# A change to a kernel

A Trainium2 kernel in raw Bass. Each change is traced through the code before it is run; then its result is given, and at the end why.

## The inputs

From the reference program:

~~~python
kernel_name = 'mk_perceiver_d1_seqx_r2_0a805f'
~~~

The reference program's inputs, by name, type and shape:

~~~text
x: float32 [64, 32, 512]
ctx_768: float32 [64, 257, 384]
L0_xattn_w_q: float32 [512, 1024]
L0_xattn_w_k: float32 [384, 1024]
L0_xattn_w_v: float32 [384, 1024]
L0_xattn_w_o: float32 [1024, 512]
L0_xattn_b_o: float32 [512]
L0_attn_w_attn: float32 [512, 1536]
L0_attn_w_proj: float32 [512, 512]
L0_attn_decay_raw: float32 [16]
L0_ffn_w1: float32 [512, 2048]
L0_ffn_b1: float32 [2048]
L0_ffn_w2: float32 [2048, 512]
L0_ffn_b2: float32 [512]
~~~

## The kernel

This version passes the check below. Parts that the changes do not touch are left out, as marked.

~~~python
from contextlib import ExitStack
import concourse.bass as bass
from concourse import mybir
F32 = mybir.dt.float32
F32R = mybir.dt.float32r
F16 = mybir.dt.float16
BF16 = mybir.dt.bfloat16
ALU = mybir.AluOpType
ACT = mybir.ActivationFunctionType
AX = mybir.AxisListType.X
P = 128
BANK = 512
QUAD = 32
HI, LO = 0, 1
# ... lines 15 to 17 left out
B, T, C = 64, 32, 512
S, CC = 257, 384
HX, DX = 16, 64
HS, DS = 16, 32
F = 2048
ROWS = B * T
INNER = HX * DX
DMA = 16
class Room:
    def __init__(self, nc, name):
        self.nc, self.name, self.stack, self.used = nc, name, ExitStack(), []
# ... lines 29 to 32 left out
    def sb(self, name, shape, dt=F32, side=None):
        return self.stack.enter_context(self.nc.sbuf_tensor(f"{self.name}_{name}", shape, dt, side=side))
    def ring(self, name, n, shape, dt=F32):
        return [self.sb(f"{name}{i}", shape, dt) for i in range(n)]
    def banks(self, name, n):
        t = self.stack.enter_context(
            self.nc.psum_tensor(f"{self.name}_bank_{name}", [P, n, BANK], F32))
        return [t[:, i, :] for i in range(n)]
    def sems(self, *names):
        made = [self.nc.alloc_semaphore(name=f"{self.name}_{n}") for n in names]
        self.used += made
        return made
    def sem_ring(self, name, n):
        return self.sems(*[f"{name}{i}" for i in range(n)])
def f32(ap):
    return ap.bitcast(F32)
def three(a, b):
    return [(a(HI), b(HI)), (a(HI), b(LO)), (a(LO), b(HI))]
def accumulate(e, out, terms):
    last = len(terms) - 1
    for n, (lhsT, rhs) in enumerate(terms):
        made = e.matmul(out, lhsT, rhs, start=n == 0, stop=n == last)
    return made
# ... lines 56 to 61 left out
class Scaled:
    def __init__(self, room, ident, ident_ready, banks, moments, z=(), parts=None, side=None, first=()):
        self.ident, self.ident_ready, self.banks, self.moments = ident, ident_ready, banks, moments
        self.first = first
# ... lines 66 to 70 left out
        self.steps, self.rooted, self.chain, self.turned, self.hi, self.lo = room.sems(
# ... lines 72 to 78 left out
    def bank(self, i):
        return self.first[i][0] if i < len(self.first) else self.banks[i % len(self.banks)]
    def last_in_bank(self, i):
        if i < len(self.first):
            return None
        if i < len(self.first) + len(self.banks):
            return i % len(self.banks) if self.first else None
        return i - len(self.banks)
# ... lines 87 to 109 left out
    def scale(self, e, i, x):
        for j, (first, _) in enumerate(self.parts):
            if i == first:
                e.wait_ge(self.steps, 7 * (j + 1))
        if not self.place and i >= max(len(self.z), len(self.first)):
# ... lines 115 to 117 left out
    def turn(self, e, i):
        bank, z = self.bank(i), self.home(i)
# ... lines 120 to 122 left out
        if self.last_in_bank(i) is not None:
            e.wait_ge(self.lo, self.last_in_bank(i) + 1)
        for k in range(C // P):
            made = e.transpose(bank[:, k * P:(k + 1) * P], z[:, k * P:(k + 1) * P], self.ident[:])
        made.then_inc(self.turned, 1)
    def high(self, e, i, zt, row):
        bank = self.bank(i).rearrange("p (k r) -> p k r", k=C // P)
        e.wait_ge(self.turned, i + 1)
        e.activation(zt[:, HI, :, row:row + P], bank, ACT.Copy).then_inc(self.hi, 1)
    def low(self, e, i, zt, row):
        bank = self.bank(i).rearrange("p (k r) -> p k r", k=C // P)
        e.wait_ge(self.hi, i + 1)
        e.tensor_tensor(zt[:, LO, :, row:row + P], bank, f32(zt[:, HI, :, row:row + P]),
                        ALU.subtract).then_inc(self.lo, 1)
class FirstRows:
    def __init__(self, nc, stack, ident, ident_ready, moments):
        room = stack.enter_context(Room(nc, "p4a"))
        self.group, self.early = 256, 4
        with ExitStack() as later:
            self.m = [later.enter_context(nc.sbuf_tensor(f"p5_m{i}", [P, C], F32)) for i in range(4)]
            self.rest = [later.enter_context(nc.sbuf_tensor(f"p5_rest{i}", [P, C], F16)) for i in range(4)]
            self.v = [later.enter_context(nc.sbuf_tensor(f"p5_v{i}", [P, C], BF16)) for i in range(4)]
        self.zts = room.ring("zt", 2, [P, 2, C // P, self.group], F32R)
        with ExitStack() as later:
# ... lines 147 to 157 stand in the diff
        self.early = 4
        self.w1 = room.sb("w1", [P, 2, C // P, C], F32R, side="right")
        self.zt = room.sb("zt", [P, 2, C // P, self.early * P], F32R, side="right")
        self.norm = Scaled(room, ident, ident_ready, [], moments, parts=[(0, self.early), (self.early, ROWS // P)],
                           side="right")
        self.w_in, = room.sems("w_in")
        self.late_in = room.sem_ring("late_in", 3)
def cross_attention(nc, kept, stack, ident, ident_ready, x_rows, w_q, w_k, w_v, w_o, b_o, ctx_dram, q_dram, o_dram,
                    x1_dram, moments, w_attn, w_proj, w_1, w_2, ffn_dram):
    G = 512
    NR, NQ, KT, NM = G // P, ROWS // G, C // P, INNER // P
    GB = 8
    GR = GB * T
    KC = CC // P
    SP = S // P
    HT = P // T
    NQD = P // QUAD
    NT = HX // HT
    NG = B // GB
# ... lines 177 to 179 left out
    KO, NX = INNER // P, GR // P
    EARLY = 6
    with Room(nc, "p2") as room:
        def carve(within, name, shape, dt=F32):
            return within.enter_context(nc.sbuf_tensor(f"p2_{name}", shape, dt))
        with ExitStack() as first:
            wq = carve(first, "wq", [P, 2, KT, INNER], F32R)
            zts = [carve(first, f"zt{i}", [P, 2, KT, G], F32R) for i in range(2)]
            xs = [carve(first, f"x{i}", [P, C])[:] for i in range(4)]
            raw = [carve(first, f"raw{i}", [P, INNER])[:] for i in range(3)]
            wkr = carve(first, "wk_raw", [P, KC, INNER])
        with ExitStack() as second:
            qo = carve(second, "qo", [P, 2, KC, GB, HX, T], F32R)
        wattn = carve(kept, "wattn", [P, 2, KT, 3 * C], F32R)
        with ExitStack() as later:
            w2_at_proj = [carve(later, f"w2_at_proj{i}", [P, 2, C], F32R) for i in range(4)]
        wproj = carve(stack, "wproj", [P, 2, KT, C], F32R)
        ahead = FirstRows(nc, stack, ident, ident_ready, moments)
        ahead.w2 = w2_at_proj
        third = room.stack
        x1s = [carve(third, f"x1_{i}", [P, C]) for i in range(3)]
        carve(third, "gap", [P, 432])
        with ExitStack() as second:
            raw.append(carve(second, "raw3", [P, INNER])[:])
        with ExitStack() as second:
            wk = carve(second, "wk", [P, 2, NM, CC], F32R)
        wo_early = carve(third, "wo_early", [P, 2, EARLY, C], F32R)
        with ExitStack() as second:
# ... lines 208 to 213 left out
            with ExitStack() as boundaries:
# ... lines 215 to 218 left out
        wo_late = carve(third, "wo_late", [P, 2, KO - EARLY, C], F32R)
        o_early, o_late = (carve(third, f"o_in{i}", [P, KO, GR]) for i in range(2))
        os_early, bias = carve(third, "o0", [P, 2, KO, GR], F32R), carve(third, "bias", [P, C])
        carve(third, "rest", [P, 384])
        with ExitStack() as second:
            wv = carve(second, "wv", [P, KC, HX, 2, DX], F32R)
        os_late = carve(third, "o1", [P, 2, KO, GR], F32R)
# ... lines 226 to 232 left out
        NQB = len(quads)
# ... lines 234 to 237 left out
            "p (h r) -> p h r", h=2)]
        plain = [probs_all[:, i * 2 * GR:(i + 1) * 2 * GR] for i in range(2)]
        x1_stats = room.ring("x1_stats", 2, [P, 6])
        small = room.ring("small", 4, [P, 4])
        x_stats = room.ring("x_stats", 2, [P, 6])
        x_moments = room.sb("x_moments", [P, ROWS // P, 2])
# ... lines 244 to 250 stand in the diff
        PROBT, TURN, MIX = NS, NS + 1, NS + 2
        def edge_bank(g, j):
            at = j % NE
            if at < NS:
                return b_score[(g * GB * NT + at) % NS]
            return (b_probt, b_turn, *b_mix)[at - NS]
        def probs_bank(b, half):
            if half == 1 and b % GB == 0:
                return b_mix[KC - 1]
            if half == 1 and b % GB == GB - 1:
                return b_score[(b * NT + 2) % NS]
# ... lines 262 to 267 left out
        b_out = [*b_mix, b_score[2]]
        b_x1 = [edge_bank(NG, j) for j in range(3)]
        b_wk = [b_probt, b_turn]
        ready, = room.sems("exp_ready")
        norm = Scaled(room, ident, ident_ready, b_score[0:2], x_moments, z=z,
                      parts=[(0, NR // 2), (NR // 2, NR), *((g * NR, (g + 1) * NR) for g in range(1, NQ))],
                      first=[(b_score[0], z[0]), (b_score[1], z[1]), (b_probt, z[2]),
                             (b_turn, blocks_in[:].rearrange("p i k c -> p (i k c)")[:, 0:C])])
        ahead.norm.banks = [b_turn]
        x_in, raw_in, q_out = (room.sem_ring(n, k) for n, k in (("x_in", 4), ("raw_in", 4), ("q_out", 3)))
        x_seen, wk_in, wq_hi, wq_pool, wq_dve, wv_hi, wv_lo = room.sems(
            "x_seen", "wk_in", "wq_hi", "wq_pool", "wq_dve", "wv_hi", "wv_lo")
        wk_turned, wk_hi, wk_lo = room.sems("wk_turned", "wk_hi", "wk_lo")
        projected, copied, lowered = room.sems("projected", "copied", "lowered")
        none_set, odds_got, odds_turned, odds_out = room.sems("none_set", "odds_got", "odds_turned", "odds_out")
        ctx_got, q_got, o_gone = (room.sem_ring(n, k) for n, k in (("ctx_got", 2), ("q_got", NQB), ("o_gone", 2)))
        blocks_got, = room.sems("blocks_got")
        odd_got, shifted, turned, ctxt_hi, ctxt_lo, ctx_hi, ctx_lo = room.sems(
            "odd_got", "shifted", "turned", "ctxt_hi", "ctxt_lo", "ctx_hi", "ctx_lo")
        scored, topped, exped, inverted, normal = room.sems(
            "scored", "topped", "exped", "inverted", "normal")
        probs_turned, probt_hi, probt_lo, mixed, out_hi, out_lo = room.sems(
            "probs_turned", "probt_hi", "probt_lo", "mixed", "out_hi", "out_lo")
        queried, qo_hi, qo_lo, qo_mid, qo_pool, valued, o_half, o_whole = room.sems(
            "queried", "qo_hi", "qo_lo", "qo_mid", "qo_pool", "valued", "o_half", "o_whole")
        w_in, o_got, x1_got, x1_gone = (room.sem_ring(n, k) for n, k in (
            ("w_in", 4), ("o_got", 2), ("x1_got", 3), ("x1_gone", 3)))
        bias_in, w_hi, w_lo, os_hi, os_lo, os_pool, put, biased, added, x1_seen = room.sems(
            "bias_in", "w_hi", "w_lo", "os_hi", "os_lo", "os_pool", "put", "biased", "added", "x1_seen")
        ffn_in, ffn_hi, ffn_lo, ffn_out = room.sems("ffn_in", "ffn_hi", "ffn_lo", "ffn_out")
        boundary, steps = [], []
        for g in range(NG + 1):
            uses, order = [], []
            for kind, t in (("o", 0), ("o", 1), ("q", 0), ("q", 1), ("o", 2), ("q", 2), ("o", 3), ("q", 3)):
# ... lines 302 to 304 left out
                elif kind == "q" and g < NG:
# ... lines 306 to 309 left out
        UNITS, ASIDE = 2 * KC, 2
# ... lines 311 to 322 left out
        def after_boundary(e, g, bank):
            bank_is_free(e, [u for j, u in enumerate(boundary[g]) if j % NE == bank][-1])
        def before_boundary(e, g, j):
            if j >= NE:
                bank_is_free(e, boundary[g][j - NE])
            elif j < 2 and g == 0:
                e.wait_ge(norm.lo, NQ * NR)
            elif j == 2 and g == 0:
                e.wait_ge(lowered, NQ * NM)
# ... lines 332 to 335 left out
            elif j == PROBT and g == 0:
                e.wait_ge(wk_lo, NM)
            elif j == PROBT:
                e.wait_ge(probt_lo, 2 * g * GB)
            elif g == 0:
                e.wait_ge(lowered, NQ * NM - 4 + j - MIX + 1)
            else:
                e.wait_ge(out_lo, KC * (g * GB - 1) + j - MIX + 1)
# ... lines 344 to 347 left out
        blocks = [([head_rows(k // 2 * 4 + k % 2 + i) for i in (0, 2)], wo(k)) for k in range(KO)]
        for c in range(3):
            cols = slice(c * C, (c + 1) * C)
# ... lines 351 to 365 left out
        def later(g):
# ... lines 367 to 369 left out
        def outs_are_split(e, g):
            if g == 0:
                e.wait_ge(os_pool, KO // 4)
            e.wait_ge(os_lo, KO // 2 * (g + 1) - KO // 4)
        def load_block(e, k):
            if k == 0:
                e.wait_ge(queried, UNITS * NT * NG)
            if last_user(k) is not None:
                e.wait_ge(w_lo, last_user(k) + 1)
# ... lines 379 to 381 left out
        def high_block(e, k):
            e.wait_ge(w_in[buffer(k)], DMA * pieces(k))
            e.activation(blocks[k][1][:, HI], w_raw[buffer(k)][:], ACT.Copy).then_inc(w_hi, 1)
        def low_block(e, k):
            e.wait_ge(w_hi, k + 1)
            e.tensor_tensor(blocks[k][1][:, LO], w_raw[buffer(k)][:], f32(blocks[k][1][:, HI]),
                            ALU.subtract).then_inc(w_lo, 1)
        def load_out(e, g):
            if g >= 2:
                outs_are_split(e, g - 2)
            if g == NG - 1:
                for i in range(2):
                    e.wait_ge(o_gone[i], DMA * NG * NT // 2)
# ... lines 395 to 403 left out
        def low_out(e, g, i, done):
            e.wait_ge(os_hi, KO // 2 * g + i + 1)
            two = slice(2 * i, 2 * i + 2)
            e.tensor_tensor(os_[g % 2][:, LO, two, :], o_in[g % 2][:, two, :], f32(os_[g % 2][:, HI, two, :]),
                            ALU.subtract).then_inc(done, 1)
# ... lines 409 to 419 left out
        def sync(e):
# ... lines 421 to 426 left out
            def store_query(n, g, m):
                rows, cols = slice(m * P, (m + 1) * P), slice(g * G, (g + 1) * G)
                e.wait_ge(copied, n + 1)
                e.dma_start(q_dram[HI, rows, cols], f32(q_hi[n % 3])).then_inc(q_out[n % 3], DMA)
                e.wait_ge(lowered, n + 1)
                e.dma_start(q_dram[LO, rows, cols], f32(q_lo[n % 3])).then_inc(q_out[n % 3], DMA)
# ... lines 433 to 444 left out
            def load_odd(b):
                if b >= 1:
                    e.wait_ge(shifted, b)
                e.dma_start(odd_in[:], ctx_dram[b, KEYS:S, :].to_broadcast([P, CC])).then_inc(odd_got, DMA)
            def load_queries(g, t):
                tile, cols = quads[t % NQB], slice(g * GR, (g + 1) * GR)
                if t == 0:
                    for i in range(3):
                        e.wait_ge(q_out[i], 2 * DMA * len(range(i, (g * GR // G + 1) * NM, 3)))
                    if g > 0:
                        e.wait_ge(queried, UNITS * NT * g)
                elif t == NQB:
                    e.wait_ge(queried, UNITS * (g * NT + 1))
# ... lines 458 to 462 left out
            def load_ffn_block(j):
                if j % PER_GROUP == 0:
                    e.wait_ge(queried, UNITS * NT * (j // PER_GROUP + 1))
# ... lines 466 to 550 left out
            e.wait_ge(valued, 2 * NT * NG)
            e.wait_ge(o_gone[0], DMA * NG * NT // 2)
            load_out(e, 1)
            load_rows(0)
            e.dma_start(bias[:], b_o[None, :].to_broadcast([P, C])).then_inc(bias_in, DMA)
            load_rows(1)
            for g in range(NG):
# ... lines 558 to 561 left out
                for n in range(g * NX, (g + 1) * NX):
# ... lines 563 to 566 left out
                    if n in loaded_at:
                        i = loaded_at[n]
                        e.wait_ge(x1_gone[i % 3], DMA * (i // 3 + 1))
                        if i >= 3:
                            e.wait_ge(ahead.norm.chain, i - 2)
                        e.dma_start(ahead.xs[i % 3][:], x1_dram[i * P:(i + 1) * P, :]).then_inc(ahead.x_in[i % 3], DMA)
        def gpsimd(e):
# ... lines 574 to 579 left out
            def split_query(g, t):
                n = g * NT + t
                hi, lo = (qo[:, s, 1, :, 4 * t:4 * t + 3:2, :].rearrange("p b h t -> p h b t") for s in (HI, LO))
# ... lines 583 to 586 left out
                e.tensor_tensor(lo, whole, f32(hi), ALU.subtract).then_inc(qo_pool, 1)
# ... lines 588 to 643 left out
            for n in range(NG * NX):
                e.wait_ge(x1_got[n % 3], DMA * (n // 3 + 1))
                e.tensor_tensor(x1s[n % 3][:], x1s[n % 3][:], bias[:], ALU.add).then_inc(biased, 1)
                if n in scaled_at_tile:
                    i = scaled_at_tile[n]
                    e.wait_ge(ahead.x_in[i % 3], DMA * (i // 3 + 1))
                    ahead.norm.scale(e, i, ahead.xs[i % 3][:])
        def tensor(e):
            def project(g, m):
                n, zt = g * NM + m, zts[g % 2]
                if n >= 4:
                    e.wait_ge(lowered, n - 3)
                accumulate(e, b_out[n % 4], [t for k in range(KT) for t in three(
                    lambda h, k=k: wq[:, h, k, m * P:(m + 1) * P],
                    lambda h, k=k: zt[:, h, k, :])]).then_inc(projected, 1)
# ... lines 659 to 680 left out
            def turn_odds():
                e.wait_ge(odds_got, (1 + KC) * DMA)
                e.wait_ge(wk_lo, NM)
# ... lines 684 to 707 left out
            def turn_probs(b, half):
                bank = probs_bank(b, half)
# ... lines 710 to 721 left out
            def mix(b, m):
                i, cols = b % 2, slice(m * P, (m + 1) * P)
# ... lines 724 to 733 left out
            def add_values(g, t, i, side, ks, bank):
                h, cols = 4 * t + 2 * i + side, slice(side * GR, (side + 1) * GR)
# ... lines 736 to 746 left out
            def project_values(g, t, j):
# ... lines 748 to 758 left out
                for u, (tile, i, bank) in enumerate(two):
# ... lines 760 to 762 left out
                    add_values(g, tile, i, 1, range(KC), bank).then_inc(valued, 1)
            def project_queries(g, t, j):
# ... lines 765 to 767 left out
                for m in range(KC):
                    cols = slice(m * P, (m + 1) * P)
# ... lines 770 to 772 left out
                    for i in range(2):
                        part = slice(i * GR, (i + 1) * GR)
                        for n, (a, b) in enumerate(((HI, HI), (HI, LO), (LO, HI))):
                            first = e.matmul(even[:, part], wk[top, a, 2 * t + i, cols], tile[top, b, i, :],
                                             start=n == 0, stop=n == 2)
                            second = e.matmul(odds[:, part], wk[low, a, 2 * t + i, cols], tile[low, b, i, :],
                                              start=n == 0, stop=n == 2)
                    first.then_inc(queried, 1)
                    second.then_inc(queried, 1)
# ... lines 782 to 785 left out
            e.wait_ge(norm.lo, NR)
            project_first()
            for g in range(NQ):
                if g > 0:
                    e.wait_ge(norm.lo, NR * (g + 1))
                for m in range(4 if g == 0 else 0, NM):
# ... lines 792 to 798 left out
            for g in range(NG + 1):
# ... lines 800 to 804 left out
                if g == NG:
                    break
                for b in range(g * GB, (g + 1) * GB):
                    first, second, last = b == g * GB, b == g * GB + 1, b == (g + 1) * GB - 1
# ... lines 809 to 811 left out
                    elif not first:
# ... lines 813 to 818 left out
                    if not first:
                        mix(b - 1, 0)
                        turn_probs(b, 0)
                        mix(b - 1, 1)
                    if last:
                        turn_probs(b, 1)
                    if not first:
                        mix(b - 1, 2)
                    if last:
                        for m in range(KC):
                            mix(b, m)
            e.wait_ge(w_lo, KO)
            for g in range(NG):
                outs_are_split(e, g)
                for n in range(g * NX, (g + 1) * NX):
                    if n >= 3:
                        e.wait_ge(added, n - 2)
                    else:
                        after_boundary(e, NG, n)
                    rows = slice((n % NX) * P, (n % NX + 1) * P)
                    accumulate(e, b_x1[n % 3], [t for k in range(KO) for t in three(
                        lambda h, k=k: os_[g % 2][:, h, k, rows],
                        lambda h, k=k: wo(k)[:, h, :])]).then_inc(put, 1)
                    if n in turned_at_tile:
# ... lines 843 to 848 stand in the diff
                e.activation(wq[:, HI, k, :], raw[k], ACT.Copy).then_inc(wq_hi, 1)
            def high_value_weights(k):
                e.wait_ge(raw_in[k], 2 * DMA)
                e.activation(wv[:, k, :, HI, :], raw[k].rearrange("p (h d) -> p h d", d=DX),
                             ACT.Copy).then_inc(wv_hi, 1)
            def high_turned(b, part):
                if part == 0 and b == 0:
# ... lines 856 to 862 left out
            def high_context(b):
                if b >= 2:
                    e.wait_ge(mixed, KC * (b - 1))
                if b == 0:
                    for i in range(3):
                        e.wait_ge(q_out[i], 2 * DMA * len(range(i, NQ * NM, 3)))
                e.wait_ge(shifted, b + 1)
                e.activation(ctx[b % 2][:, HI], ctx_in[b % 2][:], ACT.Copy).then_inc(ctx_hi, 1)
            def exponent(b, tile):
# ... lines 872 to 879 left out
                e.activation(probs[n % 6], b_score[n % NS][:, 0:S], ACT.Exp, bias=small[n % 4][:, 0:1],
                             accum_out=small[n % 4][:, 1:2]).then_inc(exped, 1)
            def high_probs(b, half):
                if half == 0 and b >= 2:
                    e.wait_ge(mixed, KC * (b - 1))
                if half == 0 and b % GB == 0:
                    e.wait_ge(queried, UNITS * NT * (b // GB + 1))
# ... lines 887 to 889 left out
            def high_mix(b, m):
                e.wait_ge(mixed, KC * b + m + 1)
                e.activation(qo[:, HI, m, b % GB, :, :].rearrange("p h t -> p (h t)"), b_mix[m],
# ... lines 893 to 901 left out
            def high_query(g, t, j):
                if g > 0:
                    e.wait_ge(valued, ((g - 1) * NT + t + 1) * 2)
                for u in range(UNITS):
                    n, m, side = (g * NT + t) * UNITS + u, u // 2, u % 2
                    bank = edge_bank(g, j + u)
                    e.wait_ge(queried, n + 1)
                    if on_pool(n):
                        if g * NT + t >= 2:
                            e.wait_ge(qo_pool, g * NT + t - 1)
                        e.activation(plain[t % 2], bank, ACT.Copy).then_inc(qo_hi, 1)
                    else:
                        e.activation(
                            qo[:, HI, m, :, 4 * t + side:4 * t + side + 3:2, :].rearrange(
                                "p b h t -> p h b t"),
                            bank.rearrange("p (h b t) -> p h b t", h=2, b=GB), ACT.Copy).then_inc(qo_hi, 1)
# ... lines 918 to 928 left out
            for g in range(NQ):
                for m in range(NM):
# ... lines 931 to 937 left out
                    e.activation(q_hi[n % 3], b_out[n % 4], ACT.Copy).then_inc(copied, 1)
# ... lines 939 to 960 left out
            for g in range(NG + 1):
# ... lines 962 to 973 left out
                for b in range(g * GB, (g + 1) * GB):
                    first, second, last = b == g * GB, b == g * GB + 1, b == (g + 1) * GB - 1
# ... lines 976 to 1018 left out
        def vector(e):
# ... lines 1020 to 1057 left out
            def low_probs(b, half):
# ... lines 1059 to 1061 left out
                hi, lo = (probt[b % 2][:, s, :, half * 2 * P:(half + 1) * 2 * P] for s in (HI, LO))
                e.tensor_tensor(lo, probs_bank(b, half).rearrange("p (s r) -> p s r", s=SP), f32(hi),
                                ALU.subtract).then_inc(probt_lo, 1)
            def low_mix(b, m):
                e.wait_ge(out_hi, KC * b + m + 1)
                hi, lo = (qo[:, s, m, b % GB, :, :].rearrange("p h t -> p (h t)") for s in (HI, LO))
# ... lines 1068 to 1075 left out
            def low_query(g, t, j):
                for u in range(UNITS):
                    n, m, side = (g * NT + t) * UNITS + u, u // 2, u % 2
# ... lines 1079 to 1081 left out
                    hi, lo = (qo[:, s, m, :, 4 * t + side:4 * t + side + 3:2, :].rearrange(
# ... lines 1083 to 1101 left out
            for g in range(NQ):
                for m in range(NM):
# ... lines 1104 to 1114 left out
                    e.tensor_tensor(q_lo[n % 3], b_out[n % 4], f32(q_hi[n % 3]), ALU.subtract).then_inc(lowered, 1)
# ... lines 1116 to 1131 left out
            for g in range(NG + 1):
# ... lines 1133 to 1144 left out
                for b in range(g * GB, (g + 1) * GB):
                    first, second, last = b == g * GB, b == g * GB + 1, b == (g + 1) * GB - 1
# ... lines 1147 to 1191 left out
            for g in range(NG):
# ... lines 1193 to 1210 left out
                for k in later(g):
# ... lines 1212 to 1218 left out
        return wattn, wproj, ahead, x1_gone, [s for s in room.used if s not in x1_gone]
def last_stages(nc, ahead, after, x1_dram, x1_gone, wattn, wproj, decay_raw, ffn_dram, x2_dram, x2_moments,
                b_1, b1, fixed_values, b_2, out_rows, ended):
    G = ahead.group
    NR, NT, KT = G // P, ROWS // P, C // P
    NB = P // T
    HG = P // DS
    NM = HS // HG
    SCALE = 1.0 / float(DS) ** 0.5
    parts = [slice(j * QUAD, (j + 1) * QUAD) for j in range(NB)]
    GF = 512
    NRF, NG, KF = GF // P, ROWS // GF, F // P
    NF = NG * KF
# ... lines 1232 to 1239 left out
    with Room(nc, "p4") as room:
        def over(within, name, shape, dt=F32):
            return within.enter_context(nc.sbuf_tensor(f"p5_{name}", shape, dt))
        zts, xs, x_in, norm = ahead.zts, ahead.xs, ahead.x_in, ahead.norm
        ys = room.ring("y", 3, [P, C])
        w_raw = room.sb("w_raw", [P, C])
        qts, kts, pieces, ht, w2 = [], [], [], [], []
        for name, tiles in (("q", qts), ("k", kts)):
            with ExitStack() as later:
                pieces += [over(later, f"pieces_{name}{i}", [P, 2, GF]) for i in range(2)]
            with ExitStack() as later:
                ht += [over(later, f"ht_{name}{i}", [P, 2, GF], F32R) for i in range(2)]
            tiles.append(room.sb(f"{name}0", [P, 2, NM, G], F32R))
            with ExitStack() as later:
                w2 += [over(later, f"w2_at_{name}{i}", [P, 2, C], F32R) for i in range(2)]
            tiles.append(room.sb(f"{name}1", [P, 2, NM, G], F32R))
        with ExitStack() as later:
            w2 += [over(later, f"w2_at_v{i}", [P, 2, C], F32R) for i in range(4)]
        vs = room.ring("v", 4, [P, 2, C], F32R)
        w2 += ahead.w2
        with ExitStack() as later:
            xs_next = [over(later, f"x{i}", [P, C]) for i in range(4)]
        sc = room.ring("scores", 2, [P, HG, NM, T])
        flat = room.ring("turned", 2, [P, HG, NM, T])
        with ExitStack() as later:
            w2 += [over(later, f"w2_at_pt{i}", [P, 2, C], F32R) for i in range(2)]
        pt = room.ring("pt", 2, [P, 2, HG, NM, T], F32R)
        with ExitStack() as later:
            sums = [over(later, f"sum{i}", [P, C]) for i in range(2)]
        y_raw = room.ring("y_raw", 2, [P, NM, NB, T])
        with ExitStack() as later:
            w2 += [over(later, f"w2_at_yt{i}", [P, 2, C], F32R) for i in range(2)]
        yt = room.ring("yt", 2, [P, 2, NM, P], F32R)
        with ExitStack() as later:
            b2 = over(later, "b2", [P, C])
        mask = room.sb("mask", [P, HG, NM, T])
        dec = room.sb("decay", [P, HS])
        dist, late = (w_raw[:, i * T:(i + 1) * T] for i in range(2))
# ... lines 1278 to 1286 stand in the diff
        zts_next = [after.zt, ahead.zt_next]
# ... lines 1288 to 1294 stand in the diff
        p_hi, p_lo, mixed, y_cut, y_hi, y_lo = room.sems("p_hi", "p_lo", "mixed", "y_cut", "y_hi", "y_lo")
        projected, added, y_seen = room.sems("projected", "added", "y_seen")
        nc.clear_and_free_semaphores(ended)
        b1_in, b2_in, consts = room.sems("b1_in", "b2_in", "consts")
        w2_in, next_in, out_gone = (room.sem_ring(n, k) for n, k in (("w2_in", WIDE), ("next_in", 4), ("out_gone", 4)))
        upped, rounded, absed, left, snapped, apart = room.sems(
            "upped", "rounded", "absed", "left", "snapped", "apart")
        gelu0, gelu1, sloped, scaled, joined, fixed = room.sems(
            "gelu0", "gelu1", "sloped", "scaled", "joined", "fixed")
        h_hi, h_lo, downed, out_cut, out_round, out_done = room.sems(
# ... lines 1305 to 1325 left out
        copied = {"q": q_lo, "k": k_lo, "v": v_lo, "p": added, "u": rounded}
        def bank_of(kind, n):
            return mm[use_at[kind, n] % 3]
# ... lines 1329 to 1341 left out
        def first_weights(s, k, f):
            return after.w1[:, s, k, f * P:(f + 1) * P] if f < KT else wattn[:, s, k, (f - KT) * P:(f - KT + 1) * P]
        def tile_at(n, first):
            g, f = divmod(n, KF)
            return [(g + 1) * NRF + (f - first) // 2] if n < NF and g + 1 < NG and f >= first and (
                f - first) % 2 == 0 and (f - first) // 2 < NRF else []
# ... lines 1348 to 1356 left out
        for n in range(NF + LAG):
            x_uses += [("y", done * NRF + i) for done in done_at(n) for i in range(NRF)]
# ... lines 1359 to 1365 left out
        norm.banks = after.norm.banks = turn_bank
        after.norm.place = lambda i: w_raw[:] if i < after.early else x_of("z", i)
        def sync(e):
# ... lines 1369 to 1382 left out
            def load_block(k):
                if k in (0, 1, 2, 3):
                    e.wait_ge(scored, NB * NT)
                elif k in (4, 5, 6, 12):
                    e.wait_ge(mixed, NB * (NT - 1))
                elif k in (7, 13):
                    e.wait_ge(mixed, NB * NT)
# ... lines 1390 to 1393 left out
                e.dma_start(f32(w2[k][:]), ffn_dram[F // C * KT + k].rearrange("s p c -> p s c")).then_inc(
# ... lines 1395 to 1397 left out
                if n >= len(xs_next):
                    was, j = x_uses[n - len(xs_next)]
                    if was == "z":
                        e.wait_ge(after.norm.turned, j + 1)
                    else:
                        e.wait_ge(out_gone[j % NRF], DMA * (j // NRF + 1))
                e.dma_start(x_of(kind, i), x2_dram[i * P:(i + 1) * P, :]).then_inc(next_in[n % len(xs_next)], DMA)
# ... lines 1405 to 1413 stand in the diff
                load_y(i)
            for k in range(KT):
                e.dma_start(f32(after.w1[:, :, k, :]), ffn_dram[k].rearrange("s p c -> p s c")).then_inc(after.w_in, DMA)
            for t in range(NT):
                if t + 7 < NT:
                    load_row("x", t + 7)
                if t == 0:
# ... lines 1421 to 1425 left out
                if t in LATE_IN:
                    c = LATE_IN[t]
                    if c == 1:
                        e.wait_ge(valued, NT)
                        e.wait_ge(keyed, NT)
                    for k in range(KT):
                        e.dma_start(f32(wattn[:, :, k, (c - 1) * C:c * C]), ffn_dram[c * KT + k].rearrange(
# ... lines 1433 to 1441 left out
            e.dma_start(b2[:], b_2[None, :].to_broadcast([P, C])).then_inc(b2_in, DMA)
# ... lines 1443 to 1445 left out
            for n in range(LOADED, NF + LAG):
                for done in done_at(n):
# ... lines 1448 to 1450 left out
                    for i in range(NRF):
                        store(done * NRF + i)
# ... lines 1453 to 1457 left out
            for i in range(NRF):
                e.wait_ge(out_gone[i], DMA * NG)
        def gpsimd(e):
# ... lines 1461 to 1485 left out
            for j, part in enumerate(parts):
                if j > 0:
                    e.wait_ge(counted, j)
                e.iota(dist[part, :], [[-1, T]], base=0, channel_multiplier=1,
                       allow_small_or_imprecise_dtypes=True).then_inc(counted, 1)
            e.wait_ge(counted, NB)
            for t in range(NT):
# ... lines 1493 to 1496 left out
                e.tensor_tensor(s, s, st[:, 0, :, None].to_broadcast([P, HS, T]),
                                ALU.subtract).then_inc(less, 1)
                e.wait_ge(inverted, t + 1)
                e.tensor_tensor(s, s, st[:, 2, :, None].to_broadcast([P, HS, T]),
# ... lines 1501 to 1516 left out
            for n in range(1, NF):
                slope(n)
                scale(n)
        def tensor(e):
            def project_slice(kind, s, first, done):
                g, zt, bank = s // 2, zts[s // 2 % 2], bank_of(kind, s)
# ... lines 1523 to 1533 stand in the diff
                accumulate(e, bank_of("v", n), [x for k in range(KT) for x in three(
                    lambda h, k=k: zts[n // NR % 2][:, h, k, rows],
                    lambda h, k=k: wattn[:, h, k, 2 * C:3 * C])]).then_inc(valued, 1)
            def scores(t):
                g, rows = t // NR, slice(t % NR * P, (t % NR + 1) * P)
                if t % NR == 0:
                    e.wait_ge(q_lo, NR * (g + 1))
                    e.wait_ge(k_lo, NR * (g + 1))
                if t == 1:
                    e.wait_ge(masked, NB)
                if t >= 2:
                    e.wait_ge(y_cut, NB * (t - 1))
                for m in range(NM):
                    for n, (a, b) in enumerate(((HI, HI), (HI, LO), (LO, HI))):
                        for j, part in enumerate(parts):
                            made = e.matmul(blocks[:, j, m].rearrange("p h k -> p (h k)"),
                                            qts[g % 2][part, a, m, rows], kts[g % 2][part, b, m, rows],
                                            start=n == 0, stop=n == 2)
                            if m == NM - 1 and n == 2:
                                made.then_inc(scored, 1)
            def mix(t):
                e.wait_ge(v_lo, t + 1)
                e.wait_ge(p_lo, t + 1)
                e.wait_ge(masked, NB * min(t + 2, NT))
                if t == NT - 1:
                    e.wait_ge(y_cut, NB * t)
                for m in range(NM):
                    for n, (a, b) in enumerate(((HI, HI), (HI, LO), (LO, HI))):
                        for j, part in enumerate(parts):
                            made = e.matmul(blocks[:, j, m], vs[t % 4][part, a, m * P:(m + 1) * P],
                                            pt[t % 2][part, b, :, m, :], start=n == 0, stop=n == 2)
                            if m == NM - 1 and n == 2:
                                made.then_inc(mixed, 1)
            def project(t):
                bank_is_free(e, "p", t)
                e.wait_ge(y_lo, t + 1)
                accumulate(e, bank_of("p", t), [x for k in range(KT) for x in three(
                    lambda h, k=k: yt[t % 2][:, h, k, :], lambda h, k=k: wproj[:, h, k, :])]).then_inc(projected, 1)
            def turn_next(i):
                e.wait_ge(norm.lo, NT - after.early + i + 1)
                after.norm.turn(e, i)
            def up(n):
                g, f = divmod(n, KF)
                zt = zts_next[g % 2]
                if f == 0:
                    e.wait_ge(after.norm.lo, NRF * (g + 1))
                if n == 0:
                    e.wait_ge(after.w_in, KT * DMA)
                if g == 0 and f > 0 and f % KT == 0:
                    e.wait_ge(after.late_in[f // KT - 1], KT * DMA)
                bank_is_free(e, "u", n)
                accumulate(e, bank_of("u", n), [t for k in range(KT) for t in three(
                    lambda s, k=k: first_weights(s, k, f),
                    lambda s, k=k: zt[:, s, k, :])]).then_inc(upped, 1)
            def down(n):
# ... lines 1589 to 1591 left out
                if n == 0:
                    e.wait_ge(y_cut, NB * NT)
                e.wait_ge(h_lo, n + 1)
                for i in range(NRF):
                    if f == 0 and g > 0:
                        e.wait_ge(out_cut, (g - 1) * NRF + i + 1)
                    for j, (lhsT, rhs) in enumerate(three(
# ... lines 1599 to 1606 stand in the diff
            project_values(1)
            for t in range(NT):
                scores(t)
                for i in next_row(t - 1):
                    turn_next(i)
                if t + 2 < NT:
                    project_slice("q", t + 2, 0, queried)
                    project_slice("k", t + 2, C, keyed)
# ... lines 1615 to 1618 left out
                if t:
                    mix(t - 1)
# ... lines 1621 to 1630 left out
            mix(NT - 1)
# ... lines 1632 to 1642 left out
        def norm_turn(e, i):
            if i > NT - after.early:
                e.wait_ge(after.norm.lo, i - (NT - after.early))
            norm.turn(e, i)
        def scalar(e):
            def high_rows(i):
                e.wait_ge(valued, NR * (i // NR - 1))
                norm.high(e, i, *ahead.place(i))
            def high_slice(kind, s, tiles, seen, done):
                half = slice(2 * (s % 2), 2 * (s % 2) + 2)
                if s // 2 >= 2:
                    e.wait_ge(scored, NB * NR * (s // 2 - 1))
                e.wait_ge(seen, s + 1)
                e.activation(tiles[s // 2 % 2][:, HI, half, :].rearrange("p m r -> p (m r)"),
                             bank_of(kind, s), ACT.Copy).then_inc(done, 1)
            def high_values(n):
                if n >= 4:
                    e.wait_ge(mixed, NB * (n - 3))
# ... lines 1661 to 1665 left out
            def cut_mix(t):
# ... lines 1667 to 1669 left out
                e.wait_ge(mixed, NB * (t + 1))
                for h, part in enumerate(parts):
                    e.activation(y_raw[i][part].rearrange("p m j q -> p j m q"),
                                 blocks[part, :, :, h, :], ACT.Copy).then_inc(y_cut, 1)
            def high_probs(t):
                if t >= 2:
                    e.wait_ge(mixed, NB * (t - 1))
                e.wait_ge(flipped, t + 1)
                e.activation(pt[t % 2][:, HI], flat[t % 2][:], ACT.Copy).then_inc(p_hi, 1)
            def high_mix(t):
# ... lines 1680 to 1682 left out
                e.wait_ge(y_cut, NB * (t + 1))
# ... lines 1684 to 1696 left out
                e.activation(g0[:], v[:], ACT.Gelu, bias=base).then_inc(gelu0, 1)
                e.activation(a[:], v[:], ACT.Gelu, bias=quarter).then_inc(gelu1, 1)
            def high_h(n):
                e.wait_ge(fixed, n + 1)
                e.activation(ht[n % SETS][:, HI, :], m_[n % SETS][:], ACT.Identity, bias=minus).then_inc(h_hi, 1)
            def rounded_sum(i):
# ... lines 1703 to 1708 stand in the diff
            e.activation(tmp2[:], tmp2[:], ACT.Exp).then_inc(logged, 1)
# ... lines 1710 to 1720 stand in the diff
                if 1 <= t and t + 1 < NT:
                    high_values(t + 1)
                for i in next_row(t - 1):
                    after.norm.high(e, i, after.zt, i * P)
                if t + 2 < NT:
                    high_slice("q", t + 2, qts, queried, q_hi)
# ... lines 1727 to 1729 left out
                if t + 2 < NT:
                    high_slice("k", t + 2, kts, keyed, k_hi)
# ... lines 1732 to 1747 left out
            for n in range(2, NF + LAG):
# ... lines 1749 to 1751 left out
                for done in done_at(n):
                    for i in range(NRF):
                        rounded_sum(done * NRF + i)
# ... lines 1755 to 1761 left out
        def vector(e):
            def low_slice(kind, s, tiles, seen, done):
                half = slice(2 * (s % 2), 2 * (s % 2) + 2)
                hi, lo = (tiles[s // 2 % 2][:, h, half, :].rearrange("p m r -> p (m r)") for h in (HI, LO))
                e.wait_ge(seen, s + 1)
                e.tensor_tensor(lo, bank_of(kind, s), f32(hi), ALU.subtract).then_inc(done, 1)
# ... lines 1768 to 1812 left out
                    e.wait_ge(out_done, i - 1)
                if i == 0:
                    e.wait_ge(b2_in, DMA)
                e.tensor_tensor(sums[i % 2][:], b_down[i % NRF], b2[:], ALU.add).then_inc(out_cut, 1)
            def output(i):
                e.wait_ge(out_round, i + 1)
                x_is_in(e, "y", i)
# ... lines 1820 to 1825 stand in the diff
            e.tensor_scalar(dist[:], dist[:], 0.0, None, ALU.max).then_inc(made, 1)
            e.wait_ge(decay_in, DMA)
            e.tensor_scalar(tmp[:], dec[:], 0.0, None, ALU.max).then_inc(made, 1)
            e.wait_ge(made, 3)
            e.scalar_tensor_tensor(out=tmp2[:], in0=dec[:], scalar=0.0, in1=tmp[:], op0=ALU.min,
                                   op1=ALU.subtract).then_inc(made, 1)
            norm.finish(e, 1)
            e.wait_ge(logged, 3)
            e.tensor_tensor(dec[:].rearrange("p (h m) -> p m h", m=NM), tmp[:].rearrange("p (m h) -> p m h", m=NM),
                            tmp2[:].rearrange("p (m h) -> p m h", m=NM), ALU.add).then_inc(made, 1)
            e.wait_ge(made, 5)
            by_head = mask[:].rearrange("p h m k -> p (h m) k")
# ... lines 1838 to 1850 stand in the diff
            for t in range(NT):
                if t == SEEN:
                    e.wait_ge(y_seen, 2 * after.early)
                    after.norm.guard(e, 0)
                if t == SEEN + 1:
                    after.norm.finish(e, 0)
                s, st = sc[t % 2], small[t % 2]
                by_head = s[:].rearrange("p h m k -> p (h m) k")
                e.wait_ge(scored, NB * (t + 1))
                for j, part in enumerate(parts):
                    e.scalar_tensor_tensor(
                        out=s[part].rearrange("p h m k -> p (h m) k"),
                        in0=blocks[part, :, :, j, :].rearrange("p h m k -> p (h m) k"),
                        scalar=SCALE, in1=mask[part].rearrange("p h m k -> p (h m) k"),
                        op0=ALU.mult, op1=ALU.add).then_inc(masked, 1)
                e.wait_ge(masked, NB * (t + 1))
# ... lines 1867 to 1869 left out
                for i in next_row(t - 1):
                    after.norm.low(e, i, after.zt, i * P)
                if t + 2 < NT:
                    low_slice("q", t + 2, qts, q_hi, q_lo)
# ... lines 1874 to 1882 left out
                if t + 2 < NT:
                    low_slice("k", t + 2, kts, k_hi, k_lo)
# ... lines 1885 to 1890 left out
                if t + 4 < NT:
                    norm.low(e, t + 4, *ahead.place(t + 4))
# ... lines 1893 to 1900 left out
            for n in range(2, NF + LAG):
# ... lines 1902 to 1912 left out
                for done in done_at(n):
                    for i in range(NRF):
                        output(done * NRF + i)
                        if i + 2 < NRF:
                            down_sum(done * NRF + i + 2)
# ... lines 1918 to 1934 left out
def build(nc, x, ctx_768, L0_xattn_w_q, L0_xattn_w_k, L0_xattn_w_v, L0_xattn_w_o, L0_xattn_b_o,
# ... lines 1936 to 1944 left out
    with ExitStack() as kept:
# ... lines 1946 to 1950 left out
        ident = kept.enter_context(nc.sbuf_tensor("ident", [P, P], F32))
        ident_ready = nc.alloc_semaphore(name="ident_ready")
        with ExitStack() as weights:
            wattn, wproj, ahead, x1_gone, ended = cross_attention(
# ... lines 1955 to 1981 left out
~~~

## The check

Each version is built for the chip and then run in the instruction-level simulator with its race detector on. The run must end, and the outputs must be finite and agree with the reference within bounds. A version can fail by a data race, a semaphore race, a deadlock, NaN or inf, wrong values, a read of memory that it has not written, or a refusal by the build. The simulator fills memory that was never written with NaN and refuses most reads of bytes that still belong to an earlier tile. The race detector takes semaphore waits and drains, with what follows from them, as order. Queue order serves between TensorE's matmuls and transposes, except in the row-tile case below; on another engine it does not order a compute instruction's write after an earlier compute instruction's read, whatever the distance. It also counts as data races, when nothing orders them, two engines on one PSUM bank and 32-partition quadrant, reads included; two matmuls from different row tiles of one tiling mode into one bank and quadrant; and two Pool instructions in which different Q7 cores both read or both write the same 16 partitions, the cores being counted from each operand's start partition. A wait on an engine's compute instruction covers its earlier compute instructions. Most reads of SBUF or PSUM bytes last written under another tensor's name are refused, padding included.

## Change 1, to the kernel above

~~~diff
--- before.py
+++ after.py
@@ -147,11 +147,19 @@
             self.zt_next = later.enter_context(nc.sbuf_tensor("p5_zt", [P, 2, C // P, C], F32R))
         self.xs = room.ring("x", 3, [P, C])
         self.x_in = room.sem_ring("x_in", 3)
+        self.queried, = room.sems("queried")
         self.norm = Scaled(room, ident, ident_ready, [], moments, z=[room.sb("z", [P, C])[:]],
                            parts=[(0, self.early), (self.early, ROWS // P)])
     def place(self, i):
         tiles = self.group // P
         return self.zts[i // tiles % 2], i % tiles * P
+    def project_slice(self, e, wattn, bank, zt, s, first):
+        for side in range(2):
+            cols = first + (2 * (s % 2) + side) * P
+            made = accumulate(e, bank[:, side * self.group:(side + 1) * self.group], [x for k in range(C // P)
+                                                                                      for x in three(
+                lambda h, k=k: wattn[:, h, k, cols:cols + P], lambda h, k=k: zt[:, h, k, :])])
+        return made
 class FirstProducts:
     def __init__(self, nc, stack, ident, ident_ready, moments):
         room = stack.enter_context(Room(nc, "p5a"))
@@ -244,7 +252,12 @@
         q_hi, q_lo = ([ctx[i][:].rearrange("p s k c -> p (s k c)")[:, j * G:(j + 1) * G] for j in range(3)]
                       for i in range(2))
         z = [probs_all[:, i * C:(i + 1) * C] for i in range(3)]
-        b_score, b_mix = room.banks("score", 3), room.banks("mix", KC)
+        b_score = room.banks("score", 3)
+        with ExitStack() as later:
+            later.enter_context(nc.psum_tensor("p2_bank_first", [P, BANK], F32))
+            at_mix = later.enter_context(nc.psum_tensor("p4_bank_mm", [P, 3, BANK], F32))
+        ahead.mm = [at_mix[:, i, :] for i in range(3)]
+        b_mix = room.banks("mix", KC)
         b_probt, b_turn = (room.banks(n, 1)[0] for n in ("probt", "turn"))
         NS = len(b_score)
         NE = NS + 2 + KC
@@ -843,6 +856,11 @@
                         if turned_at_tile[n] == 0:
                             after_boundary(e, NG, TURN)
                         ahead.norm.turn(e, turned_at_tile[n])
+            e.wait_ge(w_lo, KO + KT)
+            e.wait_ge(ahead.norm.lo, ahead.group // P)
+            for s in range(2):
+                after_boundary(e, NG, MIX + 1 + s)
+                ahead.project_slice(e, wattn, ahead.mm[s], ahead.zts[0], s, 0).then_inc(ahead.queried, 1)
         def scalar(e):
             def high_query_weights(k):
                 e.wait_ge(raw_in[k], DMA)
@@ -1278,9 +1296,10 @@
         tmp, tmp2 = (w_raw[:, 2 * T + i * HS:2 * T + (i + 1) * HS] for i in range(2))
         small = room.ring("soft", 2, [P, 3, HS])
         y_stats = room.sb("y_stats", [P, 6])
+        blocks = room.stack.enter_context(nc.psum_tensor("p4_bank_blocks", [P, NB, NM, HG, T], F32))
+        room.banks("at_mm", 3)
+        mm = ahead.mm
         turn_bank = room.banks("turn", 1)
-        mm = room.banks("mm", 3)
-        blocks = room.stack.enter_context(nc.psum_tensor("p4_bank_blocks", [P, NB, NM, HG, T], F32))
         b_down = [blocks[:, i].rearrange("p m h k -> p (m h k)") for i in range(NRF)]
         a_, g0_ = ([pair[:, i, :] for pair in pieces] for i in range(2))
         m_, w_, v_ = ahead.m, ahead.rest, ahead.v
@@ -1288,7 +1307,8 @@
         plus, minus, last, base, quarter = (fixed_values[:, i:i + 1] for i in range(5))
         y_in, y_out = (room.sem_ring(n, 3) for n in ("y_in", "y_out"))
         counted, decay_in, made, logged = room.sems("counted", "decay_in", "mask_made", "mask_logged")
-        queried, q_hi, q_lo, keyed, k_hi, k_lo = room.sems("queried", "q_hi", "q_lo", "keyed", "k_hi", "k_lo")
+        queried = ahead.queried
+        q_hi, q_lo, keyed, k_hi, k_lo = room.sems("q_hi", "q_lo", "keyed", "k_hi", "k_lo")
         valued, v_hi, v_lo = room.sems("valued", "v_hi", "v_lo")
         scored, masked, topped, less, exped, summed, inverted, normal, flipped = room.sems(
             "scored", "masked", "topped", "less", "exped", "summed", "inverted", "normal", "flipped")
@@ -1405,9 +1425,9 @@
             def store(i):
                 e.wait_ge(out_done, i + 1)
                 e.dma_start(out_rows[i * P:(i + 1) * P, :], x_of("y", i)).then_inc(out_gone[i % NRF], DMA)
+            e.dma_start(dec[:], decay_raw[None, :].to_broadcast([P, HS])).then_inc(decay_in, DMA)
             for i in range(ahead.early, ahead.early + 3):
                 load_row("x", i)
-            e.dma_start(dec[:], decay_raw[None, :].to_broadcast([P, HS])).then_inc(decay_in, DMA)
             for i in range(3):
                 e.wait_ge(x1_gone[i], DMA * len(range(i, NT, 3)))
             for i in range(3):
@@ -1523,11 +1543,7 @@
                 if kind == "q" and s % 2 == 0:
                     e.wait_ge(norm.lo, NR * (g + 1))
                 bank_is_free(e, kind, s)
-                for side in range(2):
-                    cols = first + (2 * (s % 2) + side) * P
-                    made = accumulate(e, bank[:, side * G:(side + 1) * G], [x for k in range(KT) for x in three(
-                        lambda h, k=k: wattn[:, h, k, cols:cols + P], lambda h, k=k: zt[:, h, k, :])])
-                made.then_inc(done, 1)
+                ahead.project_slice(e, wattn, bank, zt, s, first).then_inc(done, 1)
             def project_values(n):
                 rows = slice(n % NR * P, (n % NR + 1) * P)
                 bank_is_free(e, "v", n)
@@ -1599,8 +1615,6 @@
                             lambda s: ht[n % SETS][:, s, i * P:(i + 1) * P], lambda s: w2[f][:, s, :])):
                         made = e.matmul(b_down[i], lhsT, rhs, start=f == 0 and j == 0, stop=f == KF - 1 and j == 2)
                     made.then_inc(downed, 1)
-            for s in range(2):
-                project_slice("q", s, 0, queried)
             for s in range(2):
                 project_slice("k", s, C, keyed)
             project_values(0)
@@ -1703,6 +1717,8 @@
                 e.wait_ge(out_cut, i + 1)
                 e.activation(sums[i % 2][:], sums[i % 2][:], ACT.Identity, bias=plus).then_inc(out_round, 1)
             norm.root(e, 1)
+            for s in range(2):
+                high_slice("q", s, qts, queried, q_hi)
             e.wait_ge(made, 2)
             e.activation(dist[:], dist[:], ACT.Ln, bias=1.0).then_inc(logged, 1)
             e.wait_ge(made, 4)
@@ -1710,11 +1726,9 @@
             e.wait_ge(logged, 2)
             e.activation(tmp2[:], tmp2[:], ACT.Ln, bias=1.0).then_inc(logged, 1)
             for s in range(2):
-                high_slice("q", s, qts, queried, q_hi)
+                high_slice("k", s, kts, keyed, k_hi)
             e.wait_ge(made, 6)
             e.activation(mask[:], mask[:], ACT.Ln, bias=1.0).then_inc(logged, 1)
-            for s in range(2):
-                high_slice("k", s, kts, keyed, k_hi)
             high_values(0)
             high_values(1)
             for t in range(NT):
@@ -1820,6 +1834,8 @@
                 e.scalar_tensor_tensor(out=x_of("y", i), in0=sums[i % 2][:], scalar=MAGIC, in1=x_of("y", i),
                                        op0=ALU.subtract, op1=ALU.add).then_inc(out_done, 1)
             norm.guard(e, 1)
+            for s in range(2):
+                low_slice("q", s, qts, q_hi, q_lo)
             e.wait_ge(counted, NB)
             e.tensor_scalar(late[:], dist[:], 0.0, MASKED, ALU.is_lt, ALU.mult).then_inc(made, 1)
             e.wait_ge(made, 1)
@@ -1838,13 +1854,11 @@
             e.tensor_tensor(by_head, dist[:, None, :].to_broadcast([P, HS, T]),
                             dec[:, :, None].to_broadcast([P, HS, T]), ALU.mult).then_inc(made, 1)
             for s in range(2):
-                low_slice("q", s, qts, q_hi, q_lo)
+                low_slice("k", s, kts, k_hi, k_lo)
             e.wait_ge(logged, 4)
             e.scalar_tensor_tensor(out=by_head, in0=by_head, scalar=-1.0,
                                    in1=late[:, None, :].to_broadcast([P, HS, T]), op0=ALU.mult,
                                    op1=ALU.add).then_inc(made, 1)
-            for s in range(2):
-                low_slice("k", s, kts, k_hi, k_lo)
             low_values(0)
             low_values(1)
             e.wait_ge(made, 7)
~~~

### Trace

1. The diff, hunk by hunk.
 - `FirstRows` gains semaphore `queried` and method `project_slice`.
 - p2 PSUM: between `score` and `mix` a temporary `p2_bank_first` (1 bank) and `p4_bank_mm` (3 banks) are carved and released. `ahead.mm` keeps the latter.
 - p2 tensor: two slice projections at the end, after waits on `w_lo`, `ahead.norm.lo` and two `after_boundary` calls.
 - p4 PSUM: order becomes `blocks`, `at_mm`, `turn`, with `mm = ahead.mm`.
 - p4 `queried` is the `ahead` one.
 - sync: the `dec` load moves before the x rows.
 - p4 `project_slice` calls the shared method, and the q slices 0 and 1 leave the tensor queue.
 - scalar: q high moves up after `norm.root`, and k high moves before `made` 6.
 - vector: q low moves after `norm.guard(e, 1)`, and k low moves before `logged` 4.

2. PSUM addresses. p2: `score` holds banks 0-2, `first` 3, `p4_bank_mm` 4-6, so 7 of 8 banks are taken, then 4 released. After that `mix` (KC = 384/128 = 3) is 3-5, `probt` 6, `turn` 7. So mm[0] = b_mix[1], mm[1] = b_mix[2], mm[2] = b_probt. p4: `blocks` is 4*4*4*32 = 2048 fp32 = 8 KiB = banks 0-3, `at_mm` 4-6, `turn` 7. p2 fills all 8 banks, so both layouts start at bank 0. The addresses agree, and the bytes are written and read under the one name `p4_bank_mm`. The reserved `at_mm` tensor is never accessed. The names do not collide, since the old `banks("mm", 3)` is gone.

3. Are banks 4 and 5 free at the new p2 matmuls? NE = 3+2+3 = 8 and MIX = 5, so the calls are for indices 6 and 7. `edge_bank(g, 6)` is `b_mix[1]` and `edge_bank(g, 7)` is `b_mix[2]`, the right ones. Does `boundary[NG]` contain such uses, or would `[-1]` fail on an empty list? At g = NG only "o" kinds remain. NT = 4 tiles with two sums each (`valued` totals `2 * NT * NG`) give 8 uses, j = 0..7, so 6 and 7 exist. The list-building lines are partly left out, but the count fits. The x1 sums use edge banks 0-2: NG*GB*NT = 256 and 256 % 3 = 1, so score 1, 2, 0, disjoint from banks 4 and 5. `ahead.norm.banks = [b_turn]` is bank 7. No other late PSUM user is printed.

4. Operands of the new matmuls. Slices s = 0, 1 with first = 0 give columns 0..511 of `wattn`, the c = 0 part. `blocks` lists KO = 8 wo blocks, then `for c in range(3)` with `cols` first for c = 0. KT = 4 blocks follow, so `w_lo` >= 12 covers them if the unseen list keeps that order. `low_block` waits `w_hi`, so both halves are covered. `zts[0]` is 256 columns, rows 0 and 1, and `ahead.norm.lo` >= 256//128 = 2 covers exactly these. The output per side is 256 fp32 columns, so both sides fit one bank. Each group is finished before the next one's start flag. The Trainium skill's PSUM page says that flag clears bits and not data, so side 0 survives.

5. Can the new p2 waits hang? `low_block` depends on DMA and `high_block`. The printed conditions for a load are `queried` and an earlier `w_lo`, all met without the new matmuls. Row turns 0 and 1 are issued in the preceding n loop, before the `norm.lo` wait on the same queue. Nothing in p2 waits on `ahead.queried`. No cycle.

6. Semaphores. `queried` belongs to `p4a`, like `norm.lo`, which already crosses the stages. It is absent from `ended`, which takes only p2's `room.used`. p2 increments it to 2, and p4's q slices 2 onward continue to 3, 4 and so on. `high_slice` waits s+1. All increments come from TensorE. The count in p2 rises by one on roughly a hundred.

7. Removed p4 q slices take their wait with them: `norm.lo >= 2`. k slices carry no `norm.lo` wait. TensorE has already waited for `ahead.norm.lo` >= 2 in p2, the same semaphore. Banks by use order q0, q1, k0, k1, v0, v1 (table left out, call order as before) are mm 0,1,2,0,1,2. k0 takes bank 6, the old probt, idle since p2 ended. k1 waits `q_lo` 1, v0 `q_lo` 2, v1 `k_lo` 1 through `bank_is_free`. Rewriting `zts[0]` for row 4 waits `valued >= 2`, a TensorE increment issued after all readers of rows 0 and 1, the p2 ones included.

8. p4 start on ScalarE against VectorE. Vector: guard(1), low q0 (`q_hi` 1), low q1 (`q_hi` 2), then made 1..4, finish, `logged` 3, made 5 and 6, low k0/k1, `logged` 4, made 7. Scalar: root(1), high q0/q1 (`queried` 1, 2 already there), made 2, logged 1, made 4, logged 2 and 3, high k0/k1 (`keyed`), made 6, logged 4. Root needs the guard, which is first on Vector. q_hi needs only root. Made 4 needs low q, now satisfied. `logged` 3 precedes high k. High k1 needs tensor k1, which needs `q_lo` 1, satisfied earlier. Low k follows made 6 and needs `k_hi`, which scalar produces before its made 6 wait. No cycle.

9. PSUM sharing during that phase. Scalar reads bank 4 while TensorE writes bank 6. Vector reads bank 4 only after `q_hi` 1, while scalar may be on bank 5. k1 writes bank 4 only after `q_lo` 1, and that wait implies the scalar read. No two engines meet on a bank.

10. Earlier q writes in SBUF. `qts[0]` is a p4 tile whose overlays `pieces_q` and `ht_q` serve the later FFN. Could an outstanding x1 store still read those bytes? x1s are three [P, C] tiles right after `ahead`, the same place as p4's three `y` tiles; `qts` come after `y` and `w_raw`. For the bytes of the x1 tiles only the y loads need `x1_gone`, and sync still waits for it first.

11. `dec` load. It formerly preceded the `x1_gone` waits as well, so it loses no wait there. Its tile is written by that DMA, then read after `decay_in`. The body of `load_row` is left out, but moving an independent load ahead of it cannot close a cycle.

12. Values: the same products and columns as before, only earlier. Mask arithmetic keeps its `made` numbers 1 to 7, since `low_slice` increments `q_lo`/`k_lo` and not `made`.

13. Weighing. The riskiest new access is the p2 matmul into banks 4 and 5 under a name released before `mix` is allocated. `after_boundary(e, NG, MIX + 1 + s)` with the matching bank arithmetic closes it. The residue lies in the unseen block list and use table. The forecast is a pass.

Verdict before the run: it passes the check (chance of passing: 86 in 100).

### Result

The version passed the check. It also gave the right result on a Trainium2 chip.

## Why change 1 passed

A near version read memory that it had not written, or went out of bounds:

~~~text
RuntimeError: Attempt to read data for psum tensor p4_bank_mm (id: 6) accessed memory that's potentially conflicting with
  - p2_bank_mix (line 38, 
~~~

From that version to this one:

~~~diff
--- before.py
+++ after.py
@@ -253,5 +253,10 @@
                       for i in range(2))
         z = [probs_all[:, i * C:(i + 1) * C] for i in range(3)]
-        b_score, b_mix = room.banks("score", 3), room.banks("mix", KC)
+        b_score = room.banks("score", 3)
+        with ExitStack() as later:
+            later.enter_context(nc.psum_tensor("p2_bank_first", [P, BANK], F32))
+            at_mix = later.enter_context(nc.psum_tensor("p4_bank_mm", [P, 3, BANK], F32))
+        ahead.mm = [at_mix[:, i, :] for i in range(3)]
+        b_mix = room.banks("mix", KC)
         b_probt, b_turn = (room.banks(n, 1)[0] for n in ("probt", "turn"))
         NS = len(b_score)
@@ -856,5 +861,5 @@
             for s in range(2):
                 after_boundary(e, NG, MIX + 1 + s)
-                ahead.project_slice(e, wattn, b_mix[1 + s], ahead.zts[0], s, 0).then_inc(ahead.queried, 1)
+                ahead.project_slice(e, wattn, ahead.mm[s], ahead.zts[0], s, 0).then_inc(ahead.queried, 1)
         def scalar(e):
             def high_query_weights(k):
@@ -1293,5 +1298,6 @@
         y_stats = room.sb("y_stats", [P, 6])
         blocks = room.stack.enter_context(nc.psum_tensor("p4_bank_blocks", [P, NB, NM, HG, T], F32))
-        mm = room.banks("mm", 3)
+        room.banks("at_mm", 3)
+        mm = ahead.mm
         turn_bank = room.banks("turn", 1)
         b_down = [blocks[:, i].rearrange("p m h k -> p (m h k)") for i in range(NRF)]
~~~

The easiest place to break is the handover of q slices 0 and 1. They are now computed in p2 and first read in p4 through `bank_of`, so the reader must use the name the matmul wrote under. The check's text says "Most reads of SBUF or PSUM bytes last written under another tensor's name are refused".

The near version wrote through `b_mix[1 + s]` and read through `mm = room.banks("mm", 3)`. Its message names that pair: a read of `p4_bank_mm` conflicting with `p2_bank_mix`. Here `ahead.mm = [at_mix[:, i, :] for i in range(3)]` gives the early matmul and the p4 readers one tensor.

The addresses also agree. After three score banks, `p2_bank_first` takes bank 3 and `p4_bank_mm` 4 to 6. Then `mix` takes 3 to 5, so mm[0] and mm[1] lie on `b_mix[1]` and `b_mix[2]`. In p4, `blocks` is 2048 fp32, banks 0 to 3, and the unused `room.banks("at_mm", 3)` keeps 4 to 6 away from `turn`.

The other conditions are order: `after_boundary(e, NG, MIX + 1 + s)` frees the old use, `e.wait_ge(w_lo, KO + KT)` asks for 12 weight blocks, and `norm.lo` at 2 covers `zts[0]`. The near version keeps the first, so bank order alone did not suffice.

The trace in hindsight. The forecast was right. Step 2 decided it: "written and read under the one name `p4_bank_mm`", with banks 4 to 6 in both stages. Step 13 holds for bank order, where `after_boundary(e, NG, MIX + 1 + s)` and the bank arithmetic free the right banks, but it leaves out the name: the near version has that same call and was refused. What settles the name is the shared `ahead.mm` of step 2. Steps 3 (boundary list), 4 (c = 0 blocks), 7 (use table, `bank_is_free`), 10 (SBUF layout) and 11 (`load_row`) rested on left-out lines. The pass settles these doubts for the simulator, and the chip run gave the right result.

To carry over. When a product is moved into an earlier stage and stays in PSUM for a later one, check that writer and reader use one tensor name at one address, apart from the waits that free the bank.
